# A change to a kernel

A Trainium2 kernel in Tile for eight cores. Each change is traced through the code before it is run; then its result is given, and at the end why.

## The inputs

From the reference program:

~~~python
kernel_name = 'mk_prb_d1_jaxref_r8_554655'
~~~

The reference program's inputs, by name, type and shape, before any split over the cores:

~~~text
L0_attn_hidden_states: bfloat16 [4, 512, 256]
L0_attn_Wi: bfloat16 [256, 256]
L0_attn_Wf: bfloat16 [256, 256]
L0_attn_Wg: bfloat16 [256, 256]
L0_attn_Wo: bfloat16 [256, 256]
L0_attn_gnorm_w: bfloat16 [256]
L0_ffn_w_router: bfloat16 [256, 128]
L0_ffn_w_gate: bfloat16 [256, 1024]
L0_ffn_w_up: bfloat16 [256, 1024]
L0_ffn_w_down: bfloat16 [128, 256]
L0_ffn_amplitudes: bfloat16 [128, 8, 2]
L0_ffn_expert_scale: bfloat16 [128]
L0_ffn_shared_w_gate: bfloat16 [256, 256]
L0_ffn_shared_w_up: bfloat16 [256, 256]
L0_ffn_shared_w_down: bfloat16 [256, 256]
~~~

## The kernel

This version passes the check below.

~~~python
from concourse import mybir, bass
from concourse.masks import make_identity
from concourse.replica_groups import logical_to_physical_core_id, get_dma_mask_from_physical, CoreAddress
F32 = mybir.dt.float32
BF = mybir.dt.bfloat16
ACT = mybir.ActivationFunctionType
OP = mybir.AluOpType
ET = mybir.EngineType
MARK = -float(2 ** 100)
def input_shard_spec():
    return {"L0_attn_hidden_states": (("core_a", "core_b"), "hbm", None)}
def route(arm, frm, to):
    base = arm.logical - arm.logical % 8
    src = logical_to_physical_core_id(base + frm, arm.node_id_4)
    dst = logical_to_physical_core_id(base + to, arm.node_id_4)
    a = CoreAddress.from_physical(dst)
    return a.pnc, a.rid, get_dma_mask_from_physical(src, dst)
def kernel(tc, ins, outs):
    nc = tc.nc
    x_d = ins["L0_attn_hidden_states"]
    out = outs[0]
    H, E, K, I = 256, 128, 8, 128
    V, A, P, G = nc.vector, nc.scalar, nc.tensor, nc.gpsimd
    with (
        tc.sbuf_pool(name="sb", bufs=1) as sb,
        tc.psum_pool(name="pm", bufs=1) as pm,
        tc.manual_schedule(engines={ET.PE, ET.DVE, ET.Activation, ET.Pool, ET.SP}),
    ):
        def T(name, shape, dt=BF):
            return sb.tile(shape, dt, name=name)
        def PS(bank, shape, dt=F32):
            return pm.tile(shape, dt, name="mm", offset=bank * 2048)
        carry = T("carry", [128, 2])
        every = [T(f"every{j}", [128, 8, H]) for j in range(2)]
        x = T("x", [128, 2, H])
        wr = T("wr", [128, 2, E])
        wf = T("wf", [128, 2, H])
        wi = T("wi", [128, 2, H])
        wg = T("wg", [128, 2, H])
        wo = T("wo", [128, 2, H])
        gn = T("gn", [128, 2])
        amp = T("amp", [128, K, 2])
        esc = T("esc", [128, 1])
        wgate = T("wgate", [128, 2, K * I])
        wup = T("wup", [128, 2, K * I])
        wdn = T("wdn", [128, H])
        sg = T("sg", [128, 2, 2 * I])
        su = T("su", [128, 2, 2 * I])
        sd = T("sd", [128, 2, H])
        def kp(ap):
            return ap.rearrange("(c p) n -> p c n", p=128)
        for j in range(2):
            nc.sync.dma_start(out=x[:, j, :], in_=x_d[0, j * 128:(j + 1) * 128, :])
        nc.sync.dma_start(out=wr[:], in_=kp(ins["L0_ffn_w_router"][:, :]))
        nc.sync.dma_start(out=wf[:], in_=kp(ins["L0_attn_Wf"][:, :]))
        nc.sync.dma_start(out=wi[:], in_=kp(ins["L0_attn_Wi"][:, :]))
        nc.sync.dma_start(out=wg[:], in_=kp(ins["L0_attn_Wg"][:, :]))
        nc.sync.dma_start(out=wo[:], in_=kp(ins["L0_attn_Wo"][:, :]))
        for n in range(2):
            s = slice(n * 512, (n + 1) * 512)
            nc.sync.dma_start(out=wgate[:, :, s], in_=kp(ins["L0_ffn_w_gate"][:, s]))
            nc.sync.dma_start(out=wup[:, :, s], in_=kp(ins["L0_ffn_w_up"][:, s]))
            if n == 0:
                nc.sync.dma_start(out=esc[:], in_=ins["L0_ffn_expert_scale"][:].rearrange("(p o) -> p o", o=1))
        nc.sync.dma_start(out=sg[:], in_=kp(ins["L0_ffn_shared_w_gate"][:, :]))
        nc.sync.dma_start(out=su[:], in_=kp(ins["L0_ffn_shared_w_up"][:, :]))
        nc.sync.dma_start(out=sd[:], in_=kp(ins["L0_ffn_shared_w_down"][:, :]))
        nc.sync.dma_start(out=wdn[:], in_=ins["L0_ffn_w_down"][:, :])
        ident = T("ident", [128, 128])
        ones = T("ones", [128, 128])
        mhalf = T("mhalf", [128, 2], F32)
        warm = T("warm", [128, 1], F32)
        zc = T("zc", [128, 2, E + 4], F32)
        o = T("o", [128, 2, 256])
        V.memset(ones[:], 1.0)
        epsc = T("epsc", [128, 1], F32)
        V.memset(epsc[:], 1e-5)
        V.memset(warm[:], 0.0)
        V.memset(mhalf[:], -0.5)
        V.memset(zc[:, :, E:], 3.0e38)
        V.memset(o[:, :, 255:256], 0.0)
        make_identity(nc, ident[:])
        A.activation(out=warm[:], in_=warm[:], func=ACT.Exp)
        spid = nc.partition_id([ET.SP, ET.Activation])
        wps = PS(0, [128, 128])
        def dummy(n):
            for _ in range(n):
                P.matmul(wps[:], lhsT=ones[:], rhs=ones[:], start=True, stop=True)
        dummy(18)
        with tc.collective(
            replica_groups=[list(range(8))],
            shared_outs=[carry[:], every[0][:, 1:8, :], every[1][:, 1:8, :]],
            sems=10,
        ) as cc:
            G.dma_start(out=gn[:], in_=ins["L0_attn_gnorm_w"][:].rearrange("(c p) -> p c", p=128))
            G.dma_start(out=amp[:], in_=ins["L0_ffn_amplitudes"][:, :, :])
            pid = V.partition_id()
            par = pid % 2
            st = T("st", [128, 2, 6], F32)
            mv = T("mv", [128, 2, 2], F32)
            vare = T("vare", [128, 2], F32)
            rstd = T("rstd", [128, 2], F32)
            negm = T("negm", [128, 2], F32)
            xn = T("xn", [128, 2, H])
            xT = T("xT", [128, 2, 256])
            xnT = T("xnT", [128, 2, 256])
            sbc = T("sbc", [128, E], F32)
            rep = T("rep", [128, 2, E + 4], F32)
            top = T("top", [128, 2, 8], F32)
            zs = T("zs", [128, 2], F32)
            ws = T("ws", [128, 2], F32)
            ex = T("ex", [128, 2, E], F32)
            wsel = T("wsel", [128, 2, E])
            den = T("den", [128, 2], F32)
            rden = T("rden", [128, 2], F32)
            V.bn_stats(out=st[:, 0, :], in_=x[:, 0, :])
            V.bn_aggr(out=mv[:, 0, :], in_=st[:, 0, :])
            V.bn_stats(out=st[:, 1, :], in_=x[:, 1, :])
            V.tensor_scalar(out=vare[:, 0:1], in0=mv[:, 0, 1:2], scalar1=1e-5, scalar2=None, op0=OP.add)
            V.bn_aggr(out=mv[:, 1, :], in_=st[:, 1, :])
            V.tensor_scalar(out=negm[:, 0:1], in0=mv[:, 0, 0:1], scalar1=-1.0, scalar2=None, op0=OP.mult)
            V.tensor_scalar(out=vare[:, 1:2], in0=mv[:, 1, 1:2], scalar1=1e-5, scalar2=None, op0=OP.add)
            V.tensor_scalar(out=negm[:, 1:2], in0=mv[:, 1, 0:1], scalar1=-1.0, scalar2=None, op0=OP.mult)
            for j in range(2):
                G.tensor_tensor(out=rstd[:, j:j + 1], in0=vare[:, j:j + 1], in1=mhalf[:, 0:1], op=OP.pow)
            gnf = T("gnf", [128, 2], F32)
            G.tensor_scalar(out=gnf[:], in0=gn[:], scalar1=-0.25, scalar2=1.0, op0=OP.mult, op1=OP.mult)
            def wtrans(w, nm, bank):
                wT = T(nm, [128, 2, H])
                p = PS(bank, [128, 2, H], BF)
                for c in range(2):
                    for r in range(2):
                        P.transpose(p[:, c, r * 128:(r + 1) * 128], w[:, r, c * 128:(c + 1) * 128], ident[:])
                return wT, p
            def xn_tile(j, bank):
                p = PS(bank, [128, 2, 128], BF)
                V.tensor_scalar(out=xn[:, j, :], in0=x[:, j, :], scalar1=negm[:, j:j + 1], scalar2=rstd[:, j:j + 1], op0=OP.add, op1=OP.mult)
                for c in range(2):
                    P.transpose(p[:, c, :], xn[:, j, c * 128:(c + 1) * 128], ident[:])
                return p
            xtp = [PS(1 + k, [128, 2, 128], BF) for k in range(2)]
            for j in range(2):
                for c in range(2):
                    P.transpose(xtp[j][:, c, :], x[:, j, c * 128:(c + 1) * 128], ident[:])
                A.copy(out=xT[:, :, j * 128:(j + 1) * 128], in_=xtp[j][:])
            dummy(2)
            sp = PS(3, [128, E])
            for c in range(2):
                P.matmul(sp[:], lhsT=ones[:], rhs=wr[:, c, :], start=c == 0, stop=c == 1)
            A.copy(out=sbc[:], in_=sp[:])
            zp = PS(4, [128, 2, E])
            for j in range(2):
                for c in range(2):
                    P.matmul(zp[:, j, :], lhsT=xT[:, c, j * 128:(j + 1) * 128], rhs=wr[:, c, :], start=c == 0, stop=c == 1)
            wfT, wfp = wtrans(wf, "wfT", 5)
            A.copy(out=wfT[:], in_=wfp[:])
            xnp0 = xn_tile(0, 6)
            V.scalar_tensor_tensor(out=zc[:, 0, 0:E], in0=sbc[:], scalar=negm[:, 0:1], in1=zp[:, 0, :], op0=OP.mult, op1=OP.add)
            wiT, wip = wtrans(wi, "wiT", 7)
            A.copy(out=wiT[:], in_=wip[:])
            xnp1 = xn_tile(1, 1)
            V.tensor_copy(out=xnT[:, :, 0:128], in_=xnp0[:])
            V.scalar_tensor_tensor(out=zc[:, 1, 0:E], in0=sbc[:], scalar=negm[:, 1:2], in1=zp[:, 1, :], op0=OP.mult, op1=OP.add)
            V.tensor_copy(out=xnT[:, :, 128:256], in_=xnp1[:])
            wgT, wgp = wtrans(wg, "wgT", 2)
            A.copy(out=wgT[:], in_=wgp[:])
            woT, wop = wtrans(wo, "woT", 3)
            for j in range(2):
                V.max(out=top[:, j, :], in_=zc[:, j, :])
            arg = T("arg", [128, 2, E], F32)
            for j in range(2):
                V.tensor_scalar(out=arg[:, j, :], in0=zc[:, j, 0:E], scalar1=top[:, j, 4:5], scalar2=rstd[:, j:j + 1], op0=OP.subtract, op1=OP.mult)
            for j in range(2):
                V.match_replace(out=rep[:, j, :], in_to_replace=top[:, j, :], in_values=zc[:, j, :], imm_value=MARK)
            def scale_wo():
                for c in range(2):
                    V.tensor_scalar(out=woT[:, c, :], in0=wop[:, c, :], scalar1=gnf[:, c:c + 1], scalar2=None, op0=OP.mult)
            tt = [T(f"tt{m}", [128, 2, 256], F32) for m in range(2)]
            gt = T("gt", [128, 2, 256], F32)
            si = T("si", [128, 2, 256], F32)
            nv = T("nv", [128, 2, 256], F32)
            o2 = T("o2", [128, 2, 256])
            ut = T("ut", [128, 2, 256])
            sgg = T("sgg", [128, 2, 256])
            def proj_half(p, q, wT, m):
                for c in range(2):
                    P.matmul(p[:, q, :], lhsT=wT[:, c, m * 128:(m + 1) * 128], rhs=xnT[:, c, :], start=c == 0, stop=c == 1)
            fi = [PS(4 + k, [128, 2, 256]) for k in range(2)]
            for m in range(2):
                proj_half(fi[m], 0, wfT, m)
                proj_half(fi[m], 1, wiT, m)
            sq = T("sq", [128, K, 2], F32)
            pp = T("pp", [128, K], F32)
            ps4 = T("ps4", [128, 4], F32)
            ps2 = T("ps2", [128, 2], F32)
            ps1 = T("ps1", [128, 1], F32)
            pr = T("pr", [128, 1], F32)
            mixf = T("mixf", [128, K], F32)
            mix = T("mix", [128, K])
            G.tensor_tensor(out=sq[:], in0=amp[:], in1=amp[:], op=OP.mult)
            G.tensor_tensor(out=pp[:], in0=sq[:, :, 0], in1=sq[:, :, 1], op=OP.add)
            G.tensor_tensor(out=ps4[:], in0=pp[:, 0:4], in1=pp[:, 4:8], op=OP.add)
            G.tensor_tensor(out=ps2[:], in0=ps4[:, 0:2], in1=ps4[:, 2:4], op=OP.add)
            G.tensor_tensor(out=ps1[:], in0=ps2[:, 0:1], in1=ps2[:, 1:2], op=OP.add)
            G.tensor_scalar(out=ps1[:], in0=ps1[:], scalar1=1e-8, scalar2=1.0, op0=OP.add, op1=OP.mult)
            def gates_si(m):
                V.scalar_tensor_tensor(out=si[:, m, :], in0=tt[m][:, 1, :], scalar=1.0, in1=fi[m][:, 1, :], op0=OP.add, op1=OP.mult)
            def gates_nv(m):
                V.scalar_tensor_tensor(out=nv[:, m, :], in0=tt[m][:, 0, :], scalar=1.0, in1=si[:, m, :], op0=OP.subtract, op1=OP.mult)
            for m in range(2):
                A.activation(out=tt[m][:], in_=fi[m][:], func=ACT.Tanh, scale=0.5)
                G.tensor_scalar(out=gt[:, m, :], in0=tt[m][:, 0, :], scalar1=0.5, scalar2=0.5, op0=OP.mult, op1=OP.add)
            for j in range(2):
                A.activation(out=ex[:, j, :], in_=arg[:, j, :], func=ACT.Exp, accum_out=zs[:, j:j + 1])
            A.activation(out=warm[:], in_=warm[:], func=ACT.Silu)
            gates_si(0)
            V.reciprocal(out=pr[:], in_=ps1[:])
            gates_nv(0)
            G.tensor_tensor(out=mixf[:], in0=pp[:], in1=esc[:].to_broadcast([128, K]), op=OP.mult)
            G.tensor_scalar(out=mix[:], in0=mixf[:], scalar1=pr[:, 0:1], scalar2=1.0, op0=OP.mult, op1=OP.mult)
            for j in range(2):
                V.scalar_tensor_tensor(out=wsel[:, j, :], in0=rep[:, j, 0:E], scalar=MARK, in1=ex[:, j, :], op0=OP.is_equal, op1=OP.mult, accum_out=ws[:, j:j + 1])
            gates_si(1)
            V.scalar_tensor_tensor(out=den[:], in0=zs[:], scalar=1e-8, in1=ws[:], op0=OP.mult, op1=OP.add)
            gates_nv(1)
            V.reciprocal(out=rden[:], in_=den[:])
            def gate_up(j, n, bg, bu):
                tj = slice(j * 128, (j + 1) * 128)
                s = slice(n * 512, (n + 1) * 512)
                g, u = PS(bg, [128, 512]), PS(bu, [128, 512])
                for c in range(2):
                    P.matmul(g[:], lhsT=xnT[:, c, tj], rhs=wgate[:, c, s], start=c == 0, stop=c == 1)
                for c in range(2):
                    P.matmul(u[:], lhsT=xnT[:, c, tj], rhs=wup[:, c, s], start=c == 0, stop=c == 1)
                return g, u
            def mm_gu(p, w, j, n):
                for c in range(2):
                    P.matmul(p[:], lhsT=xnT[:, c, j * 128:(j + 1) * 128], rhs=w[:, c, n * 512:(n + 1) * 512], start=c == 0, stop=c == 1)
            def act(nm, g):
                sgt = T("sgt" + nm, [128, 512])
                A.activation(out=sgt[:], in_=g[:], func=ACT.Silu)
                return sgt
            def mul(nm, sgt, u):
                bas = T("bas" + nm, [128, 4, 128])
                V.tensor_tensor(out=bas[:].rearrange("p a b -> p (a b)"), in0=sgt[:], in1=u[:], op=OP.mult)
                return bas
            def mul_c(nm, sgt, u, j):
                bas = T("bas" + nm, [128, 4, 128])
                for k in range(4):
                    V.scalar_tensor_tensor(out=bas[:, k, :], in0=u[:, k * 128:(k + 1) * 128], scalar=cj[:, j, 4 + k:5 + k],
                                           in1=sgt[:, k * 128:(k + 1) * 128], op0=OP.mult, op1=OP.mult)
                return bas
            tjs = [slice(j * 128, (j + 1) * 128) for j in range(2)]
            rs = T("rs", [128, 2], F32)
            rse = T("rse", [128, 2], F32)
            mT = T("mT", [128, 2, 128])
            shg = T("shg", [128, 2, 256])
            hT = T("hT", [128, 2, 256])
            apx = T("apx", [128, 2, H], F32)
            ub1 = T("ub1", [128, 512])
            wselT = T("wselT", [128, 2, 128])
            cj = T("cj", [128, 2, K], F32)
            diag = {}
            def mk_diag(j, n):
                diag[j, n] = T(f"diag{j}{n}", [128, 4, 128])
                G.affine_select(out=diag[j, n][:], in_=cj[:, j, n * 4:n * 4 + 4].unsqueeze(2).to_broadcast([128, 4, 128]),
                                compare_op=OP.is_equal, fill=0.0, base=0, pattern=[[0, 4], [-1, 128]], channel_multiplier=1)
            g00, u00 = gate_up(0, 0, 0, 1)
            gp = PS(2, [128, 2, 256])
            for m in range(2):
                proj_half(gp, m, wgT, m)
            g01, u01 = PS(6, [128, 512]), PS(7, [128, 512])
            mm_gu(g01, wgate, 0, 1)
            wtp = PS(4, [128, 2, 128], BF)
            for j in range(2):
                P.transpose(wtp[:, j, :], wsel[:, j, :], ident[:])
            V.tensor_copy(out=wselT[:], in_=wtp[:])
            mm_gu(u01, wup, 0, 1)
            g10, u10 = PS(5, [128, 512]), PS(4, [128, 512])
            mm_gu(g10, wgate, 1, 0)
            cp = PS(4, [128, 2, K])
            for j in range(2):
                P.matmul(cp[:, j, :], lhsT=wselT[:, j, :], rhs=mix[:], start=True, stop=True)
            def get_cj():
                V.tensor_tensor(out=cj[:], in0=cp[:], in1=rden[:].unsqueeze(2).to_broadcast([128, 2, K]), op=OP.mult)
            with tc.If(par == 0) as even:
                for m in range(2):
                    V.tensor_tensor_scan(out=o[:, m, :], data0=gt[:, m, :], data1=nv[:, m, :], initial=0.0, op0=OP.mult, op1=OP.add)
                    if m == 0:
                        get_cj()
            with even.Else():
                scale_wo()
                get_cj()
            for arm in tc.SwitchCoreId([ET.Pool], n=128):
                r = arm.logical % 8
                if r % 2 == 0:
                    pnc, rid, mask = route(arm, r, r + 1)
                    for m in range(2):
                        cc.remote_dma(carry[:, m:m + 1], o[:, m, 255:256], remote_sem=cc.sems[m], pid=pnc, routing_id=rid, dma_engine_mask=mask)
                else:
                    for m in range(2):
                        cc.wait_inc(cc.sems[m], bin(route(arm, r - 1, r)[2]).count("1"), acquire=[carry[:, m:m + 1]])
            for j, n in ((0, 0), (0, 1), (1, 0), (1, 1)):
                mk_diag(j, n)
            sgt00 = act("00", g00)
            sgt01 = act("01", g01)
            bas00 = mul("00", sgt00, u00)
            A.activation(out=sgg[:], in_=gp[:], func=ACT.Silu)
            sgt10 = act("10", g10)
            g11, u11 = PS(0, [128, 512]), PS(1, [128, 512])
            hg, hu = PS(6, [128, 2, 256]), PS(2, [128, 2, 256])
            mm_gu(g11, wgate, 1, 1)
            for m in range(2):
                proj_half(hg, m, sg, m)
            mm_gu(u11, wup, 1, 1)
            mm_gu(u10, wup, 1, 0)
            A.activation(out=shg[:], in_=hg[:], func=ACT.Silu)
            init = T("init", [128, 2], F32)
            with tc.If(par == 1) as odd:
                for m in range(2):
                    V.tensor_copy(out=init[:, m:m + 1], in_=carry[:, m:m + 1])
                    V.tensor_tensor_scan(out=o[:, m, :], data0=gt[:, m, :], data1=nv[:, m, :], initial=init[:, m:m + 1], op0=OP.mult, op1=OP.add)
            with odd.Else():
                scale_wo()
            for c in range(2):
                A.activation(out=o2[:, c, :], in_=o[:, c, :], func=ACT.Square)
            for m in range(2):
                proj_half(hu, m, su, m)
            bas01 = mul("01", sgt01, u01)
            mps = [PS(3, [128, 128]), PS(1, [128, 128])]
            fs = [PS(5, [128, H]), PS(7, [128, H])]
            rp = PS(6, [128, 2])
            aps = [None, None]
            def combo(j, n, b):
                for k in range(4):
                    P.matmul(mps[j][:], lhsT=b[:, k, :], rhs=diag[j, n][:, k, :], start=(n == 0 and k == 0), stop=(n == 1 and k == 3))
            def p_ap(j):
                for c in range(2):
                    P.matmul(aps[j][:], lhsT=ut[:, c, tjs[j]], rhs=woT[:, c, :], start=c == 0, stop=c == 1)
            def p_sd(j, last):
                for c in range(2):
                    P.matmul(fs[j][:], lhsT=hT[:, c, tjs[j]], rhs=sd[:, c, :], start=False, stop=last and c == 1)
            def h_mul(j):
                V.tensor_tensor(out=hT[:, :, tjs[j]], in0=shg[:, :, tjs[j]], in1=hu[:, :, tjs[j]], op=OP.mult)
            P.matmul(fs[0][:], lhsT=ident[:], rhs=x[:, 0, :], start=True, stop=False)
            for j in range(2):
                for c in range(2):
                    P.matmul(rp[:, j:j + 1], lhsT=o2[:, c, tjs[j]], rhs=ones[:, 0:1], start=c == 0, stop=c == 1)
            A.copy(out=ub1[:], in_=u11[:])
            A.activation(out=rse[:], in_=rp[:], func=ACT.Identity, scale=0.0625 / H, bias=epsc[:])
            sgt11 = act("11", g11)
            def p_ut(j):
                G.tensor_tensor(out=ut[:, :, tjs[j]], in0=o[:, :, tjs[j]], in1=sgg[:, :, tjs[j]], op=OP.mult)
            p_ut(0)
            G.tensor_tensor(out=rs[:, 0:1], in0=rse[:, 0:1], in1=mhalf[:, 0:1], op=OP.pow)
            p_ut(1)
            G.tensor_tensor(out=rs[:, 1:2], in0=rse[:, 1:2], in1=mhalf[:, 0:1], op=OP.pow)
            combo(0, 0, bas00)
            combo(0, 1, bas01)
            aps[0] = PS(6, [128, H])
            p_ap(0)
            h_mul(0)
            A.copy(out=mT[:, 0, :], in_=mps[0][:])
            p_sd(0, False)
            P.matmul(fs[0][:], lhsT=mT[:, 0, :], rhs=wdn[:], start=False, stop=True)
            A.activation(out=apx[:, 0, :], in_=aps[0][:], func=ACT.Copy, scale=rs[:, 0:1])
            bas10 = mul("10", sgt10, u10)
            bas11 = mul("11", sgt11, ub1)
            h_mul(1)
            fins = [every[j][:, 0, :] for j in range(2)]
            V.tensor_tensor(out=fins[0], in0=apx[:, 0, :], in1=fs[0][:], op=OP.add)
            combo(1, 0, bas10)
            combo(1, 1, bas11)
            aps[1] = PS(0, [128, H])
            p_ap(1)
            P.matmul(fs[1][:], lhsT=ident[:], rhs=x[:, 1, :], start=True, stop=False)
            p_sd(1, False)
            A.copy(out=mT[:, 1, :], in_=mps[1][:])
            A.activation(out=apx[:, 1, :], in_=aps[1][:], func=ACT.Copy, scale=rs[:, 1:2])
            P.matmul(fs[1][:], lhsT=mT[:, 1, :], rhs=wdn[:], start=False, stop=True)
            V.tensor_tensor(out=fins[1], in0=apx[:, 1, :], in1=fs[1][:], op=OP.add)
            def tot(arm, ranks):
                return sum(bin(route(arm, q, 0)[2]).count("1") for q in ranks)
            pieces = ((0, (0,), 'S'), (0, (1,), 'S'), (0, (2, 4), 'A'), (0, (3, 5), 'S'), (1, (0, 1), 'A'), (0, (6, 7), 'S'), (1, (2, 4, 6), 'A'), (1, (3, 5, 7), 'S'))
            for arm in tc.SwitchCoreId([ET.Pool], n=128):
                r = arm.logical % 8
                if r:
                    for j in range(2):
                        g = [p[0] == j and r in p[1] for p in pieces].index(True)
                        pnc, rid, mask = route(arm, r, 0)
                        cc.remote_dma(every[j][:, r, :], fins[j], remote_sem=cc.sems[2 + g], pid=pnc, routing_id=rid, dma_engine_mask=mask)
                else:
                    for g, (j, q, _) in enumerate(pieces):
                        far = [p for p in q if p]
                        if far:
                            cc.wait_inc(cc.sems[2 + g], tot(arm, far), acquire=[every[j][:, p, :] for p in far])
        o_v = out[:, :, :].flatten().rearrange("(r j p h) -> j p r h", j=2, p=128, h=H)
        with tc.If(spid == 0):
            for j, q, e in pieces:
                s = slice(q[0], q[-1] + 1, q[1] - q[0] if len(q) > 1 else 1)
                eng = nc.scalar if e == "A" else nc.sync
                eng.dma_start(out=o_v[j, :, s, :], in_=every[j][:, s, :])
~~~

## The check

Each version is built for the chip and then run in the instruction-level simulator with its race detector on. The run must end, and the outputs must be finite and agree with the reference within bounds. A version can fail by a data race, a semaphore race, a deadlock, NaN or inf, wrong values, a read of memory that it has not written, or a refusal by the build. The simulator fills memory that was never written with NaN and refuses most reads of bytes that still belong to an earlier tile. Tile gives a tile its slot at its first write; tiles of one tag take their slots in the order in which the code first writes them, while other ready work may be reordered; a deadlock over slots is found when the kernel is built. The race detector takes semaphore waits and drains, with what follows from them, as order. Queue order serves between TensorE's matmuls and transposes, except in the row-tile case below; on another engine it does not order a compute instruction's write after an earlier compute instruction's read, whatever the distance. It also counts as data races, when nothing orders them, two engines on one PSUM bank and 32-partition quadrant, reads included; two matmuls from different row tiles of one tiling mode into one bank and quadrant; and two Pool instructions in which different Q7 cores both read or both write the same 16 partitions, the cores being counted from each operand's start partition. A wait on an engine's compute instruction covers its earlier compute instructions. Most reads of SBUF or PSUM bytes last written under another tensor's name are refused, padding included.

## Change 1, to the kernel above

~~~diff
--- before.py
+++ after.py
@@ -291,6 +291,35 @@
             with even.Else():
                 scale_wo()
                 get_cj()
+            def send_carry(m):
+                for arm in tc.SwitchCoreId([ET.Pool], n=128):
+                    r = arm.logical % 8
+                    if r % 2 == 0:
+                        pnc, rid, mask = route(arm, r, r + 1)
+                        cc.remote_dma(carry[:, m:m + 1], o[:, m, 255:256], remote_sem=cc.sems[m], pid=pnc, routing_id=rid, dma_engine_mask=mask)
+                    else:
+                        cc.wait_inc(cc.sems[m], bin(route(arm, r - 1, r)[2]).count("1"), acquire=[carry[:, m:m + 1]])
+            send_carry(0)
+            mk_diag(0, 0)
+            send_carry(1)
+            for j, n in ((0, 1), (1, 0), (1, 1)):
+                mk_diag(j, n)
+            mm_gu(u01, wup, 0, 1)
+            g10, u10 = PS(5, [128, 512]), PS(4, [128, 512])
+            mm_gu(g10, wgate, 1, 0)
+            cp = PS(4, [128, 2, K])
+            for j in range(2):
+                P.matmul(cp[:, j, :], lhsT=wselT[:, j, :], rhs=mix[:], start=True, stop=True)
+            def get_cj():
+                V.tensor_tensor(out=cj[:], in0=cp[:], in1=rden[:].unsqueeze(2).to_broadcast([128, 2, K]), op=OP.mult)
+            with tc.If(par == 0) as even:
+                for m in range(2):
+                    V.tensor_tensor_scan(out=o[:, m, :], data0=gt[:, m, :], data1=nv[:, m, :], initial=0.0, op0=OP.mult, op1=OP.add)
+                    if m == 0:
+                        get_cj()
+            with even.Else():
+                scale_wo()
+                get_cj()
             for arm in tc.SwitchCoreId([ET.Pool], n=128):
                 r = arm.logical % 8
                 if r % 2 == 0:
@@ -300,8 +329,6 @@
                 else:
                     for m in range(2):
                         cc.wait_inc(cc.sems[m], bin(route(arm, r - 1, r)[2]).count("1"), acquire=[carry[:, m:m + 1]])
-            for j, n in ((0, 0), (0, 1), (1, 0), (1, 1)):
-                mk_diag(j, n)
             sgt00 = act("00", g00)
             sgt01 = act("01", g01)
             bas00 = mul("00", sgt00, u00)
~~~

### Trace

1. The diff, in order.
- Hunk 1a adds `send_carry(m)`, a `SwitchCoreId` on Pool holding one `remote_dma` into `carry[:, m:m + 1]` on `cc.sems[m]`, or one `wait_inc`. It is called for m = 0 and 1, with `mk_diag(0, 0)` between the calls and the other three diags after them.
- Hunk 1b repeats the block from `mm_gu(u01, wup, 0, 1)` to the end of the even/else If. It touches bank 7 (`u01`), new tiles `g10` (bank 5), `u10` and `cp` (bank 4), `cj`, `o` and `woT`.
- The old `SwitchCoreId` loop stays below as context, so `cc.sems[0]` and `cc.sems[1]` are used again.
- Hunk 2 removes the old loop of four `mk_diag` calls.

2. Names. `send_carry` uses `route`, `carry`, `o` and `cc`, all defined earlier. `mk_diag` needs `cj`, and the first If writes it in both arms through `get_cj()`. Each `diag{j}{n}` is created once, since the old loop is gone. Combos read `diag[j, n]` later. Nothing is read before it is written here.

3. PSUM: does the repeated block break slots?
- `u01` is rewritten with `start=True` for c = 0, so the sum is formed afresh. Nobody has read it before, and both groups are TensorE writes in one queue.
- The first `g10` on bank 5 is written and never read. The second `g10` takes bank 5 afterwards, again from TensorE.
- The first `u10` is never written, so it takes no slot. The new `u10` is written at `mm_gu(u10, wup, 1, 0)`, after the second `cp`, the order the original already had.
- The second `cp` on bank 4 needs the first `cp` released, that is, the first `get_cj` done on VectorE. That `get_cj` depends only on the first `cp` matmuls and `rden`. No cycle appears.

4. `cj` is written a second time after Pool reads it in the diags. VectorE's second `get_cj` must wait until `mk_diag(1, 1)` has finished. On Pool, that instruction follows `send_carry(1)`.
- On an even core, `send_carry(1)` needs the first scan of m = 1, which is in the first If.
- On an odd core, it waits for the even partner's sends, which depend on the partner's first scans only.
The partner's sends need no data from the odd core at this stage, so the chain ends and does not deadlock. The second `cj` has the same values, so the diags built from the first one remain right.

5. `woT` and `o`. On odd cores `scale_wo()` runs twice with the same inputs from `wop` in bank 3, which is not reused until `mps[0]`. The result is the same, and same-engine write order is Tile's to synchronise. On even cores each scan rewrites `o[:, m, :]` with the same data, including column 255, which the first `remote_dma` reads. Is that overwrite ordered after the DMA's read? Tile tracks write-after-read dependences, and the transfer is an access of `o` known to it. How local completion of `cc.remote_dma` is signalled is not in the printed lines, so this remains possible but not established.

6. The carry semaphores. Take ranks 0 and 1, m = 0, and n = `bin(mask).count("1")` of the route.
- Rank 0 sends DMA A in `send_carry(0)`: +n on rank 1's `cc.sems[0]`.
- Rank 0 sends DMA B in the retained loop: another +n on the same semaphore, 2n in all.
- Rank 1 waits once for n in `send_carry(0)` and once for n in the retained loop.
In the passing version each of these semaphores saw one DMA and one wait. Totals match (2n sent, 2n awaited), so the count does not starve.

7. Does anything order B after rank 1's first wait? Rank 0 reaches B after its own sends, its own diags and its second scan. All of those depend on rank 0's data alone. In the even arm there is no `wait_inc`, and rank 1 sends nothing back to rank 0 before the final exchange on `cc.sems[2 + g]`. Rank 1 may therefore be late at its first wait, while A and B both increment `cc.sems[0]`.

8. Could an order inside rank 0 rescue it? Suppose the second scan waits for A to finish, so that A precedes B. Suppose also that A's n increments land before B's. Even so, B's increments are not ordered with rank 1's first wait: it can find the semaphore anywhere from n to 2n. If `wait_inc` consumes or adjusts the semaphore, that change is unordered with B's increments as well. Without such an order, both DMAs are in flight on one semaphore. The Trainium skill's page on DMA says that one DMA's early engine completions can then fill the count for the other, and calls for one semaphore per in-flight slot. Both cases leave an increment unordered with a wait.

9. The same holds for m = 1 on `cc.sems[1]`, and for pairs 2/3, 4/5 and 6/7. On every schedule the missing edge from receiver to sender is absent.

10. `carry` itself: B writes `carry[:, m:m + 1]` after the first `acquire`. The only reader, `V.tensor_copy(out=init...)` in the odd If, comes after the second wait. No read lies between the two writes. The repeated write has the same bytes, so wrong values are unlikely; a data race between A and B remains a lesser possibility, depending on step 5.

11. Remaining places. The final exchange uses `sems[3]` to `sems[9]`, for seven of the eight pieces, unchanged, and `sems=10` still covers all indices. SBUF gains no new tile. New operands repeat forms already in the kernel. The retained loop is Pool only, and removing the later diag loop takes away no explicit wait.

12. Weighing. The repeated compute is redundant but harmless. The decisive fault is the reuse of `cc.sems[0]` and `cc.sems[1]` by a second remote DMA, with no acknowledgement from the odd core between its first wait and the even core's second send. That absence does not depend on schedule. The overwrite of `o` against the first transfer's read is only possible and ranks second. The forecast is a report of a semaphore race on the carry semaphores.

Verdict before the run: it fails with a semaphore race (chance of passing: 8 in 100).

### Result

The version failed with a data race.

~~~text
concourse.bass_interp.WorkerRaceCondition: Worker process crashed during simulation: 4 (exit code 1), 6 (exit code 1)
Worker 4 raised bass_rust.RaceCondition: Multi-core race on carry_102: prior op issued by core 2, current op issued by core 2 (detected on core 3)
WRITE(carry_102) without proper synchronization with prior op WRITE(carry_102) that updates collective_0_88 to 16, but this WRITE only waited on collective_0_88 >= 0.
Prior Instruction I-381 :  PL RemoteDMAHostgenTriggerAnt wait:S[monotonic_255]>=R[Pool_monotonic_255_cnt] out=[dt.bfloat16@carry_102_set:[[2, 128], [1, 1]]] in=[dt.bfloat16@o_141_set+255:[[512, 128], [1, 1]]] local_sem_update=SyncUpdate(sync_type='semaphore', id=132, ant_name='DMAHOSTGEN1_88', update_mode='sem-add-imm', update_value=16, update_reg=None) dma_engine_masks=[65535] alu_ops=[0] n_srcs=[1] n_dsts=[1] dst_core_ids=[7] dst_routing_ids=[0] dst_write_sems=[101] dst_write_sem_names=['collective_0_88'] src_core_ids=[256] src_read_sems=[256] src_read_sem_names=['']  layer=timed_kernel
Current Instruction I-671 :  PL RemoteDMAHostgenTriggerAnt wait:S[monotonic_255]>=R[Pool_monotonic_255_cnt] out=[dt.bfloat16@carry_102_set:[[2, 128], [1, 1]]] in=[dt.bfloat16@o_141_set+255:[[512, 128], [1, 1]]] local_sem_update=SyncUpdate(sync_type='semaphore', id=134, ant_name='DMAHOSTGEN3_88', update_mode='sem-add-imm', update_value=16, update_reg=None) dma_engine_masks=[65535] alu_ops=[0] n_srcs=[1] n_dsts=[1] dst_core_ids=[7] dst_routing_ids=[0] dst_write_sems=[101] dst_write_sem_names=['collective_0_88'] src_core_ids=[256] src_read_sems=[256] src_read_sem_names=['']  layer=timed_kernel
Prior Instruction Traceback:
File "kernel.py", line 302, in kernel
send_carry(0)
File "kernel.py", line 299, in send_carry
cc.remote_dma(carry[:, m:m + 1], o[:, m, 255:256], remote_sem=cc.sems[m], pid=pnc, routing_id=rid, dma_engine_mask=mask)
~~~

## Trying a fix

Step 10 names this write pair: I-381 from `send_carry(0)` and I-671, likely the retained loop's, both write core 3's `carry` from core 2, the latter waiting only for `collective_0_88 >= 0`. Dropping that loop keeps the new split and cures m = 1 too.

~~~diff
--- before.py
+++ after.py
@@ -321,13 +321,4 @@
                 scale_wo()
                 get_cj()
-            for arm in tc.SwitchCoreId([ET.Pool], n=128):
-                r = arm.logical % 8
-                if r % 2 == 0:
-                    pnc, rid, mask = route(arm, r, r + 1)
-                    for m in range(2):
-                        cc.remote_dma(carry[:, m:m + 1], o[:, m, 255:256], remote_sem=cc.sems[m], pid=pnc, routing_id=rid, dma_engine_mask=mask)
-                else:
-                    for m in range(2):
-                        cc.wait_inc(cc.sems[m], bin(route(arm, r - 1, r)[2]).count("1"), acquire=[carry[:, m:m + 1]])
             sgt00 = act("00", g00)
             sgt01 = act("01", g01)
~~~

Each `carry` column now has one remote write, one announced count and one later reader, so no second write or increment remains. The repeated scan still overwrites `o` column 255 after the send reads it, and the second `get_cj` follows the diags' reads of `cj`; Tile should order both. PSUM banks and the remaining tile order are unchanged. A hidden fault around that overwrite is the main risk, and a modest one. Chance of passing: 87 in 100.

The patched version passed the check.

The pass confirms that one send per `carry` column is enough, and that the repeated scan over `o` and the second `get_cj` bring no race that the check sees; it was not run on a chip. The patch cures the fault. It gives up only the duplicated exchange and keeps the split sends with `mk_diag(0, 0)` between them. The repeated matmuls, `get_cj`, scans and `scale_wo` stay as redundant work that could be removed too.

## Why change 1 failed

A second write to the same remote bytes by another instruction must be ordered after the first one's landing. The rule comes from the message, which asks for the receiver's count. The even arm has no `wait_inc`, and nothing returns from the odd core before the final exchange, so the sender cannot have learned of it. In the kernel above, one loop was the only sender of `carry`, once per column.

On a chip only the checker objects, as far as the printed code shows: both sends carry the same value from the repeated scan, and no chip run was made.

The trace in hindsight. Step 10 went wrong. It met the failing pair, saying "B writes `carry[:, m:m + 1]` after the first `acquire`", then set wrong values aside because "The repeated write has the same bytes" and left a data race as "a lesser possibility, depending on step 5". The check counts unordered accesses, whatever their values, and local completion, which step 5 was about, is not the receiver's count. The claim that B writes after the first `acquire` is false too: the `acquire` is on the odd core and holds nothing on the sender. Step 7 had already found no edge back.

Step 12 ranked the semaphore above the bytes; the message names WRITE against WRITE. Steps 4 and 6 to 8 treated `cc.wait_inc` as a wait that holds Pool. By default it only declares a gain, and later readers of `carry` wait. Step 8's "consumes or adjusts" was a guess. Its "Even so" is also wrong: if B's increments are ordered after those of A that the wait counts, they are safe, even when nothing orders them after the wait itself. Step 5's doubt about `o` was not borne out: the patched version keeps the second scan and passed. Step 6 counted correctly: 2n sent, 2n announced.

To carry over. When an edit duplicates a remote send, look for an order from the first write's landing on the receiver back to the sender's second write of the same bytes. Equal values and matching semaphore totals do not supply it.
